# A change to a kernel

A Trainium2 kernel in raw Bass. Each change is traced through the code before it is run; then its result is given, and at the end why.

## The inputs

From the reference program:

~~~python
kernel_name = 'mk_gnn_resnorm_d1_gnn_r32_179265'
_drawn_inputs = setup_inputs
def setup_inputs(seed: int=0):
    np.random.seed(seed)
    _w = jnp.asarray
    def _rec_inputs():
        import jax
        import jax.numpy as jnp
        _gk = jax.random.key(seed)
        x = -0.0003713 + 1 * jax.random.normal(jax.random.fold_in(_gk, 1), (3125, 128), jnp.float32)
        src = jax.random.randint(jax.random.fold_in(_gk, 2), (50000,), 0, 3125, jnp.int32)
        dst = jax.random.randint(jax.random.fold_in(_gk, 3), (50000,), 0, 3125, jnp.int32)
        _o = jnp.argsort(dst, stable=True)
        src = src[_o]
        dst = dst[_o]
        return (x, src, dst)
    x, src, dst = _rec_inputs()
    def _L0_gnn_setup():
        import jax, jax.numpy as jnp
        import numpy as np
        N_NODES = 3125
        N_EDGES = 18750
        H = 128
        NUM_STEPS = 5
        key = jax.random.key(seed)
        ks = jax.random.split(key, 8)
        s = 0.05
        return {'x': jax.random.normal(ks[0], (N_NODES, H), dtype=jnp.float32), 'edge_index': jax.random.randint(ks[1], (2, N_EDGES), 0, N_NODES, dtype=jnp.int64), 'W_msg': jax.random.normal(ks[2], (H, H), dtype=jnp.float32) * s, 'b_msg': jax.random.normal(ks[3], (H,), dtype=jnp.float32) * s, 'W_ih': jax.random.normal(ks[4], (3 * H, H), dtype=jnp.float32) * s, 'W_hh': jax.random.normal(ks[5], (3 * H, H), dtype=jnp.float32) * s, 'b_ih': jax.random.normal(ks[6], (3 * H,), dtype=jnp.float32) * s, 'b_hh': jax.random.normal(ks[7], (3 * H,), dtype=jnp.float32) * s}
    _L0_gnn_all = _L0_gnn_setup()
    _L0_gnn_in = {k: v for k, v in _L0_gnn_all.items() if k in ('W_msg', 'b_msg', 'W_ih', 'W_hh', 'b_ih', 'b_hh')}
    del _L0_gnn_all
    return {'x': x, 'src': src, 'dst': dst, 'L0_gnn_W_msg': _L0_gnn_in['W_msg'], 'L0_gnn_b_msg': _L0_gnn_in['b_msg'], 'L0_gnn_W_ih': _L0_gnn_in['W_ih'], 'L0_gnn_W_hh': _L0_gnn_in['W_hh'], 'L0_gnn_b_ih': _L0_gnn_in['b_ih'], 'L0_gnn_b_hh': _L0_gnn_in['b_hh']}
def setup_inputs(seed=0):
    import zlib
    import numpy as np
    out = dict(_drawn_inputs(seed))
    spreads = {}
    factors = {}
    for name, (base, spread) in spreads.items():
        noise = np.random.default_rng([zlib.crc32(name.encode()), seed]).standard_normal(out[name].shape)
        drawn = base * np.exp(spread * noise) if base else spread * noise
        out[name] = jnp.asarray(drawn.astype(out[name].dtype))
    for name, factor in factors.items():
        out[name] = (out[name] * factor).astype(out[name].dtype)
    return out
~~~

## The kernel

This version passes the check below. Parts that the changes do not touch are left out, as marked.

~~~python
from contextlib import ExitStack
import concourse.bass as bass
from concourse import mybir
ALU = mybir.AluOpType
ACT = mybir.ActivationFunctionType
F32 = mybir.dt.float32
F32R = mybir.dt.float32r
BF16 = mybir.dt.bfloat16
I32 = mybir.dt.int32
U8 = mybir.dt.uint8
P = 128
H = 128
STEPS = 5
EPS = 1e-5
ROUND = 1.5 * 2.0 ** 23
GROUP = 16
RANGES = P // GROUP
PLANES = 3
WIN = 320
HALF = 64
REPEAT = 128
BANKS = 8
BANK = 512
COLS = 5
KEYS = 6
LEGS = 7
HOTS = 3
STAGED = 8
LATE = 4
SLOTS = 10
LINE = 32
LOG_256 = 5.545177444479562
R_BANK, Z_BANK, IN_BANK, HN_BANK = 0, 1, 2, 7
AGG_BANKS = (4, 5)
MSG_BANKS = (3, 6)
COUNT_BANKS = (6, 7)
LATE_BANK = 6
W_BANKS = (6, 5)
X_BANKS = (3, 2)
SLOT_BANKS = (0, 1, 7)
MSG_BANKS_FIRST = (4, 5)
ROWS_BANK, SUM_BANK = 0, 6
SOONER = 4
SPREAD_AT, USE_AT = 7, 9
GATES_AT = 6
BY_ACT = (2, 5, 8, 11)
def gnn_kernel(nc, x, src, dst, w_msg, b_msg, w_ih, w_hh, b_ih, b_hh, out):
    N = x.shape[0]
    E = src.shape[0]
    KT = -(-N // P)
    GT = P // GROUP
    TAIL = N - (KT - 1) * P
    GLAST = -(-TAIL // GROUP)
    KLAST = GLAST * GROUP
    PT = GT // 2
    FULL_PAIRS = (KT - 1) * PT
    PAIRS = KT * PT
    NP = (KT - 1) * P + KLAST
    LW = NP // LEGS
    CW = -(-NP // (PLANES * RANGES * 4)) * 4
    WORDS = RANGES * CW
    WIDE = (LEGS - 1) * LW
    DR = 125
    DW = E // DR
    UNITS = -(-KT // 2)
    PIECES = UNITS
    FB = NP // BANKS
    SIDES = 2
    assert (KT - 1) % 2 == 0 and LW * LEGS == NP <= PLANES * WORDS and LW <= BANK and LW % 2 == 0
    assert DR * DW == E and 2 * KLAST == P and WIN > 2 * REPEAT and WIN == 2 * P + HALF and 2 * HALF == P
    assert PAIRS <= P and GLAST == PT and FB * BANKS == NP
    with ExitStack() as ctx:
        def sb(name, shape, dt):
            return ctx.enter_context(nc.sbuf_tensor(name, shape, dt))
        def sem(name):
            return ctx.enter_context(nc.semaphore(name))
        def lines(size):
            return -(-size // LINE) * LINE
        ARENA = lines(nc.sbuf_base)
        end = [0]
        def at(name, shape, dt, offset):
            size = 1 if dt == U8 else 2 if dt == BF16 else 4
            for n in shape[1:]:
                size *= n
            end[0] = max(end[0], offset + lines(size))
            return nc.alloc_sbuf_tensor_at(name, shape, dt, offset=ARENA + offset)
        class Row:
            def __init__(self, offset):
                self.offset = offset
            def next(self, name, shape, dt):
                size = 2 if dt == BF16 else 4
                for n in shape[1:]:
                    size *= n
                tensor = at(name, shape, dt, self.offset)
                self.offset += lines(size)
                return tensor
        kept = Row(0)
        A = kept.next("A", [P, KT, WORDS], I32)
# ... lines 99 to 104 left out
        AT_WORK = kept.offset
# ... lines 106 to 108 left out
        AT_HOTS = counting.offset
# ... lines 110 to 120 left out
        def work(name):
            return later.next(name, [P, LW], F32)[:, :]
# ... lines 123 to 129 left out
        AT_FIRST_MSG = apart.offset
# ... lines 131 to 138 left out
        w_raw = prep.next("w_raw", [P, 7, P], F32)
        thr_row = prep.next("thr_row", [P, SIDES, PAIRS], F32)
        below = prep.next("below", [P, SIDES, PAIRS], F32)
        row_of = prep.next("row_of", [P, SIDES, DW], I32)
        before_too = prep.next("before_too", [P, DW], F32)
        win_src = prep.next("win_src", [P, SIDES, WIN], I32)
        win_dst = prep.next("win_dst", [P, SIDES, WIN], I32)
        plane = prep.next("plane", [P, SIDES, WIN], F32)
        word = prep.next("word", [P, SIDES, WIN], F32)
        rng = prep.next("rng", [P, SIDES, WIN], I32)
        column = prep.next("column", [P, SIDES, WIN], F32)
        key = prep.next("key", [P, SIDES, WIN], F32)
        apart_key = prep.next("apart_key", [P, SIDES, WIN], F32)
        assert prep.offset <= KT * WORDS * 4
        general = Row(0)
        def gen(name, n, dt=F32):
            return general.next(name, [P, n], dt)[:, :]
# ... lines 156 to 162 left out
        hT = sb("hT", [P, NP], F32)
# ... lines 164 to 166 left out
        small = sb("small", [P, 40], F32)
        assert arena is not None
        PS = ctx.enter_context(nc.psum_tensor("PS", [P, BANKS, BANK], F32))
        bih = small[:, 0:3]
# ... lines 171 to 179 left out
        before = small[0:PAIRS, 17:19]
# ... lines 181 to 189 left out
        pair_place = small[0:PAIRS, 32:33]
        flag = small[0:1, 33:34].bitcast(I32)
        def span(flat, b):
            return flat[:, b * LW:(b + 1) * LW]
        def segments(lo, hi):
            found = []
            while lo < hi:
                a, w = divmod(lo, WORDS)
                n = min(hi - lo, WORDS - w)
                found.append((a, w, w + n, lo))
                lo += n
            return found
        def width(u):
            return min(2, KT - 2 * u)
        def tiles_of(u):
            return slice(2 * u, 2 * u + width(u))
# ... lines 206 to 213 left out
        distance_made, matched_made, repeats_made, matched_summed, flag_set = (
            sem(n) for n in ("distance_made", "matched_made", "repeats_made", "matched_summed", "flag_set"))
        w_turned, w_kept, x_turned, x_kept = (sem(n) for n in ("w_turned", "w_kept", "x_turned", "x_kept"))
        hots_ready, counted, count_kept = sem("hots_ready"), sem("counted"), sem("count_kept")
        stored = [sem("stored0"), sem("stored1")]
# ... lines 219 to 230 left out
        gs_src_in, gs_idle, gs_consts, gs_rows, gs_msg_made, gs_msg_kept, gs_msg_stored = (
            sem(n) for n in ("gs_src_in", "gs_idle", "gs_consts", "gs_rows", "gs_msg_made", "gs_msg_kept", "gs_msg_stored"))
# ... lines 233 to 237 left out
        messages = nc.dram_tensor("messages", (N, H), F32, kind="Internal").ap()
        MU = -(-KT // 4)
        dst_2d = dst.rearrange("(a b) -> a b", b=DW)
        src_2d = src.rearrange("(a b) -> a b", b=DW)
        def by_tile(nodes, tiles, a, z):
            return nodes[a * P:z * P, :].rearrange("(k p) h -> p k h", p=P), tiles[:, a:z, :]
        def last_tile(nodes, tiles):
            return nodes[(KT - 1) * P:N, :], tiles[0:TAIL, KT - 1, :]
        COLS_OF = ((0, 1, 2), (2, 3, 4))
        def sides(p):
            return range(2 if p < FULL_PAIRS else 1)
        def hots(p, side):
            return (2 * p + side if p < FULL_PAIRS else FULL_PAIRS + p) + 1
        def landed(k):
            return 16 * GT * (k // 2 + 1)
        SPREADS = tuple(segments(0, WIDE))
        SPREAD_FOR = tuple(max(i for i, s in enumerate(SPREADS) if s[3] < (j + 1) * LW) + 1 for j in range(LEGS - 1))
        ITEMS = tuple((k, j) for k in range(KT) for j in range(LEGS - 1))
        def items_until(p):
            return max(0, p - USE_AT) * (LEGS - 1) // PT
        CASTS = tuple((k, i) for k in range(KT) for i in range(len(SPREADS)))
        def casts_until(p):
            k, n = divmod(max(0, p - SPREAD_AT), PT)
            return len(SPREADS) * k + min(n, len(SPREADS))
        EARLY = 8
        IN_FIRST = {2: (0,), 4: (1, 2), 6: (3, 4)}
        AT_PIECE = {7: (10,), 8: (11,), 9: (12,)}
        AT_PIECE_FIRST = {1: (5,), 2: (6,), 3: (7,), 6: (8, 9), 7: (10,), 8: (11,), 9: (12,)}
        def leg_of(p):
            return min(p, NP - 1) // LW
        def unit_needs(u):
            return leg_of(2 * P * (u + 1) - 1) + 1
        def late_units(t):
            return range(5 if t == 1 else EARLY + 2, UNITS)
        SEQUENCE = tuple((t, b, e) for t in range(1, STEPS) for b in range(LEGS) for e in range(PIECES))
        SLOT_OF = {at_piece: n for n, at_piece in enumerate(SEQUENCE)}
        MADE, USED = {}, {}
# ... lines 275 to 286 left out
        def slot_free(at_piece):
            n = SLOT_OF[at_piece]
            return USED[SEQUENCE[n - SLOTS]] if n >= SLOTS else None
        def expansions(at_piece):
            t, b, e = at_piece
            for a, w, z, lo in segments(b * LW, (b + 1) * LW):
                o = lo - b * LW
                yield (ring[:, SLOT_OF[at_piece] % SLOTS, 0:width(e), o:o + z - w],
                       A_bytes[:, tiles_of(e), w:z, a])
        ENDS = [0] + [min((b + 1) * LW // P, KT) for b in range(LEGS - 1)] + [KT]
        QUADS = tuple(range(ENDS[b], ENDS[b + 1]) for b in range(LEGS))
        RES_DONE = tuple(ENDS[1:])
        assert all(len(q) <= 4 for q in QUADS)
        def rows(k):
            return KLAST if k == KT - 1 else P
        def msg32(t, i):
            buffer = msg32_first if t == 0 else msg32_later
            return buffer[:, (t * UNITS + i) % 2, :, :]
        def msg_bank(t, i):
            return (MSG_BANKS_FIRST if t == 0 else MSG_BANKS)[(t * UNITS + i) % 2]
        block = ctx.enter_context(nc.Block())
        @block.sync
        def _(sp):
# ... lines 310 to 321 left out
            sp.wait_ge(flag_set, 1)
            fast = sp.value_load(flag, min_val=0, max_val=1)
            with sp.If(fast == 1):
                for p in range(PAIRS):
# ... lines 326 to 348 left out
        def _(pool):
            nc.gpsimd.iota(thr_row[0:DR, :, :].rearrange("p s (k q) -> p s k q", q=PT),
                           pattern=[[P // 2, SIDES], [P, KT], [GROUP, PT]], base=0, channel_multiplier=0,
                           allow_small_or_imprecise_dtypes=True)
            nc.gpsimd.iota(pair_no, pattern=[[0, 1]], base=0, channel_multiplier=1)
# ... lines 354 to 365 left out
            pool.wait_ge(rows_set, 1)
            for s in range(SIDES):
                nc.gpsimd.indirect_dma_start(
                    out=row_of[0:PAIRS, s, :], out_offset=None, in_=dst_2d,
                    in_offset=bass.IndirectOffsetOnAxis(ap=row_i[:, s:s + 1], axis=0)).then_inc(rows_in, 16)
            nc.gpsimd.memset(keyT[:, :, :], 0.0).then_inc(keys_zeroed, 1)
# ... lines 372 to 376 left out
            for data, to, landed_in in ((src_2d, win_src, src_in), (dst_2d, win_dst, win_dst_in)):
                for s in range(SIDES):
                    nc.gpsimd.indirect_dma_start(
                        out=to[0:PAIRS, s, :], out_offset=None, in_=data,
                        in_offset=bass.IndirectOffsetOnAxis(ap=start_i[:, s:s + 1], axis=1)).then_inc(landed_in, 16)
            pool.wait_ge(flag_set, 1)
            fast = pool.value_load(flag, min_val=0, max_val=1)
            with pool.If(fast == 1):
                pool.wait_ge(first_made, LEGS)
# ... lines 386 to 393 left out
            with pool.Else():
# ... lines 395 to 397 left out
                def hold_wait(n):
                    pool.wait_ge(gs_idle, n)
                    nc.gpsimd.tensor_tensor(g_idle[:, 1:2], g_idle[:, 0:1], g_idle[:, 0:1], ALU.add).then_inc(gs_idle, 1)
                nc.gpsimd.memset(g_idle[:, 0:1], 0.0).then_inc(gs_idle, 1)
                with pool.Fori(0, STEPS) as t:
                    pool.wait_ge(gs_msg_stored, t * 32 + (32 + 16))
                    hold_wait(t * (DW + 1) + 1)
                    with pool.Fori(0, DW) as e:
                        pool.wait_ge(gs_index, t * DW + (e + 1))
                        hold_wait(t * (DW + 1) + (e + 2))
                        nc.gpsimd.indirect_dma_start(
                            out=g_edge[0:DR, :], out_offset=None, in_=messages,
                            in_offset=bass.IndirectOffsetOnAxis(ap=g_index[0:DR, :], axis=0)).then_inc(gs_edges_in, 16)
                pool.wait_ge(gs_edges_in, 16 * DW * STEPS)
        @block.tensor
        def _(pe):
            def message(t, u):
# ... lines 415 to 417 left out
                else:
                    pe.wait_ge(x_kept, u // 2 + 1)
                if n_before >= 2:
                    pe.wait_ge(msg32_ready, n_before - 1)
# ... lines 422 to 427 left out
            def turn_nodes(i):
                if i >= 2:
                    pe.wait_ge(x_kept, i - 1)
                for k in range(4 * i, min(4 * i + 4, KT)):
                    n = rows(k)
                    mm = pe.transpose(PS[:, X_BANKS[i % 2], (k % 4) * P:(k % 4) * P + n], y[0:n, k, :], ident[0:n, 0:n])
                mm.then_inc(x_turned, 1)
            def turn_back(g):
                if g >= 2:
                    pe.wait_ge(y_made, g - 1)
                for n, k in enumerate(QUADS[g]):
                    mm = pe.transpose(PS[0:rows(k), MSG_BANKS[g % 2], n * P:(n + 1) * P],
                                      hT[:, k * P:k * P + rows(k)], ident[:, :])
                mm.then_inc(out_turned, 1)
            pe.wait_ge(consts_made, 1)
            pe.wait_ge(below_made, 1)
            for s in range(SIDES):
                mm = pe.matmul(PS[0:PAIRS, ROWS_BANK, s:s + 1], below[0:DR, s, 0:PAIRS], ones[0:DR, :], start=True, stop=True)
            mm.then_inc(rows_counted, 1)
# ... lines 447 to 464 left out
            pe.wait_ge(repeats_made, 1)
            pe.matmul(PS[0:1, SUM_BANK, 0:1], matched, ones[0:PAIRS, :], start=True, stop=False)
            for s in range(SIDES):
                mm = pe.matmul(PS[0:1, SUM_BANK, 0:1], repeats[:, s:s + 1], minus[0:PAIRS, :], start=False, stop=(s == 1))
            mm.then_inc(matched_summed, 1)
            pe.wait_ge(x_in[1], 48)
            pe.wait_ge(flag_set, 1)
            fast = pe.value_load(flag, min_val=0, max_val=1)
            with pe.If(fast == 1):
                def count(p):
                    if p >= 2:
                        pe.wait_ge(count_kept, p - 1)
                    for side in sides(p):
                        pe.wait_ge(hots_ready, hots(p, side))
                        for n, c in enumerate(COLS_OF[side]):
                            mm = pe.matmul(PS[:, COUNT_BANKS[p % 2], side * CW:(side + 1) * CW],
                                           hot_key[:, p % HOTS, :, 3 * side + n], hot_row[:, p % HOTS, c, :],
                                           start=(n == 0), stop=(n == 2))
                    mm.then_inc(counted, 1)
                def both_parts(k, bank, moving):
                    last = 1 if k == KT - 1 else 2
                    for part in range(last):
                        mm = pe.matmul(PS[:, bank, 0:LW], parts[:, k, part, :], moving, start=(k == 0 and part == 0),
                                       stop=(k == KT - 1), skip_group_check=True)
                    return mm
                def wide(k, j):
                    if j == 0:
                        pe.wait_ge(parts_ready, k // 2 + 1)
                    if (k, MSG_BANKS_FIRST[0]) == (0, j):
                        pe.wait_ge(msg32_ready, UNITS)
                    pe.wait_ge(spread_made, k * len(SPREADS) + SPREAD_FOR[j])
                    return both_parts(k, j, spread[:, k % 2, j * LW:(j + 1) * LW])
                def last_leg(k):
                    pe.wait_ge(late_made, k + 1)
                    return both_parts(k, LATE_BANK, late[:, k % LATE, :])
                for p in range(PAIRS):
                    count(p)
                    if 3 + p < -(-KT // 4):
                        turn_nodes(3 + p)
                    if SOONER + p < UNITS:
                        message(0, SOONER + p)
                    for k, j in ITEMS[items_until(p):items_until(p + 1)]:
                        wide(k, j).then_inc(spread_used, 1)
                pe.wait_ge(count_kept, PAIRS)
                to_do = ITEMS[items_until(PAIRS):]
                whole = [(k, j) for k, j in to_do if k == KT - 2]
                for k, j in to_do:
                    if k < KT - 2:
                        wide(k, j).then_inc(spread_used, 1)
                for k in range(KT - 2):
                    last_leg(k).then_inc(late_used, 1)
                for k, j in whole:
                    wide(k, j).then_inc(spread_used, 1)
                last_leg(KT - 2).then_inc(late_used, 1)
                for j in range(LEGS - 1):
                    wide(KT - 1, j).then_inc(first_made, 1)
                last_leg(KT - 1).then_inc(first_made, 1)
                def gates(t, b, units=()):
                    done = t * LEGS + b
                    hb = span(hT[:, :], b)
                    gb = agg[b % 2]
                    if t == 0:
                        gb = span(first[:, :], b)
                        if b == 0:
                            pe.wait_ge(kept_by_act, 2)
                            pe.wait_ge(kept_by_dve, 1)
                        elif b == 1:
                            pe.wait_ge(kept_by_act, 4)
                            pe.wait_ge(kept_by_dve, 3)
                    else:
                        pe.wait_ge(agg_kept, done - LEGS + 1)
                    if done:
                        pe.wait_ge(rz_ready, done)
                    for g, bank in enumerate((R_BANK, Z_BANK)):
                        pe.matmul(PS[:, bank, 0:LW], wT[:, 3 + g, :], hb, start=True, stop=False)
                        mm = pe.matmul(PS[:, bank, 0:LW], wT[:, g, :], gb, start=False, stop=True)
                    mm.then_inc(rz_made, 1)
                    for u in units:
                        message(t + 1, u)
                    if done:
                        pe.wait_ge(pre_ready, done)
                    pe.matmul(PS[:, HN_BANK, 0:LW], wT[:, 5, :], hb, start=True, stop=True)
                    pe.matmul(PS[:, IN_BANK, 0:LW], wT[:, 2, :], gb, start=True, stop=True).then_inc(n_made, 1)
                for b in range(LEGS):
                    gates(0, b, IN_FIRST.get(b, ()))
                def product(t, b, e):
                    at_piece = (t, b, e)
                    pe.wait_ge(*MADE[at_piece])
                    for k in range(2 * e, 2 * e + width(e)):
                        last = 1 if k == KT - 1 else 2
                        for part in range(last):
                            mm = pe.matmul(PS[:, AGG_BANKS[(t * LEGS + b) % 2], 0:LW], parts[:, k, part, :],
                                           ring[:, SLOT_OF[at_piece] % SLOTS, k % 2, :],
                                           start=(k == 0 and part == 0), stop=(k == KT - 1))
                    mm.then_inc(USED[at_piece][0], 1)
                def step(t):
                    last = t == STEPS - 1
                    for b in range(LEGS):
                        banks_used = (t - 1) * LEGS + b
                        if banks_used >= 2:
                            pe.wait_ge(agg_kept, banks_used - 1)
                        for e in range(PIECES):
                            if b == 0:
                                for u in (AT_PIECE_FIRST if t == 1 else AT_PIECE).get(e, ()):
                                    message(t, u)
                                pe.wait_ge(parts_ready, t * UNITS + e + 1)
                            if b > 0 and e == GATES_AT:
                                gates(t, b - 1)
                                if last and b >= 2:
                                    pe.wait_ge(h_ready, t * LEGS + b - 1)
                                    turn_back(b - 2)
                            product(t, b, e)
                            if b == LEGS - 1 and not last and 1 <= e <= EARLY:
                                message(t + 1, e - 1)
                    if not last:
                        message(t + 1, EARLY)
                        message(t + 1, EARLY + 1)
                    gates(t, LEGS - 1)
                for t in range(1, STEPS):
                    step(t)
                for g in (LEGS - 2, LEGS - 1):
                    pe.wait_ge(h_ready, (STEPS - 1) * LEGS + g + 1)
                    turn_back(g)
            with pe.Else():
                for i in range(3, -(-KT // 4)):
                    turn_nodes(i)
                pe.wait_ge(gs_consts, 1)
                pe.wait_ge(h_ready, BANKS)
                with pe.Fori(0, STEPS) as t:
                    pe.wait_ge(h_ready, t * BANKS + BANKS)
                    for u in range(MU):
                        pe.wait_ge(gs_msg_kept, t * MU + (u + 1))
                        for k in range(4 * u, min(4 * u + 4, KT)):
                            n = rows(k)
                            mm = pe.matmul(PS[0:n, 0, (k % 4) * H:(k % 4 + 1) * H], hT[:, k * P:k * P + n], wT[:, 6, :],
                                           start=True, stop=True)
                        mm.then_inc(gs_msg_made, 1)
                    pe.wait_ge(gs_msg_kept, t * MU + (MU + 1))
                    for r in range(BANKS):
                        pe.matmul(PS[:, r, 0:FB], g_zero, g_iota[:, 0:FB], start=True, stop=False, skip_group_check=True)
                    with pe.Fori(0, DW) as e:
                        pe.wait_ge(gs_edges_in, t * (16 * DW) + e * 16 + 16)
                        pe.wait_ge(gs_hot, t * DW + (e + 1))
                        for r in range(BANKS):
                            mm = pe.matmul(PS[:, r, 0:FB], g_edge[0:DR, :], g_hot[0:DR, r * FB:(r + 1) * FB],
                                           start=False, stop=False, skip_group_check=True)
                        mm.then_inc(gs_used, 1)
                    for r in range(BANKS):
                        mm = pe.matmul(PS[:, r, 0:FB], g_zero, g_iota[:, 0:FB], start=False, stop=True,
                                       skip_group_check=True)
                    mm.then_inc(gs_summed, 1)
                    pe.wait_ge(gs_agg_kept, t + 1)
                    for b in range(BANKS):
                        hb, gb = hT[:, b * FB:(b + 1) * FB], g_agg[:, b * FB:(b + 1) * FB]
                        pe.wait_ge(h_ready, t * BANKS + (BANKS + b))
                        for g in range(2):
                            pe.matmul(PS[:, 2 + g, 0:FB], wT[:, 3 + g, :], hb, start=True, stop=False)
                            pe.matmul(PS[:, 2 + g, 0:FB], wT[:, g, :], gb, start=False, stop=True)
                        pe.matmul(PS[:, 4, 0:FB], wT[:, 5, :], hb, start=True, stop=True)
                        pe.matmul(PS[:, 5, 0:FB], wT[:, 2, :], gb, start=True, stop=True).then_inc(gs_gates_made, 1)
                pe.wait_ge(h_ready, STEPS * BANKS + BANKS)
                for g in range(LEGS):
                    turn_back(g)
        @block.scalar
        def _(act):
            act.dma_start(w_raw[:, 6, :], w_msg).then_inc(w_in, 16)
            act.dma_start(w_raw[:, 0:3, :], w_ih.rearrange("(g p) h -> p g h", p=P)).then_inc(w_in, 16)
            act.dma_start(w_raw[:, 3:6, :], w_hh.rearrange("(g p) h -> p g h", p=P)).then_inc(w_in, 16)
            act.dma_start(bmsg[:, :], bass.AP(tensor=b_msg.tensor, offset=b_msg.offset,
                                              ap=[[0, P], [1, H]])).then_inc(b_in, 16)
            with nc.allow_non_contiguous_dma(reason="biases to partitions, 384 numbers each"):
                act.dma_start(bih, b_ih.rearrange("(g p) -> p g", p=P)).then_inc(b_in, 16)
                act.dma_start(bhh, b_hh.rearrange("(g p) -> p g", p=P)).then_inc(b_in, 16)
            act.wait_ge(w_turned, 1)
            nc.scalar.activation(wT[:, 0:4, :], PS[:, W_BANKS[0], :].rearrange("p (g h) -> p g h", g=4), ACT.Copy)
            nc.scalar.activation(wT[:, 4:7, :], PS[:, W_BANKS[1], 0:3 * P].rearrange("p (g h) -> p g h", g=3),
                                 ACT.Copy).then_inc(w_kept, 1)
            def keep_nodes(i):
                lo, hi = 4 * i * P, min(4 * (i + 1) * P, NP)
                act.wait_ge(x_turned, i + 1)
                nc.scalar.activation(hT[:, lo:hi], PS[:, X_BANKS[i % 2], 0:hi - lo], ACT.Copy).then_inc(x_kept, 1)
            def high_part(t, u):
                act.wait_ge(msg32_ready, t * UNITS + u + 1)
                if width(u) == 2:
                    nc.scalar.activation(parts[:, 2 * u:2 * u + 2, 0, :], msg32(t, u), ACT.Copy).then_inc(high_ready, 1)
                else:
                    nc.scalar.activation(parts[0:KLAST, KT - 1, 0, :], msg32(t, u)[0:KLAST, 0, :], ACT.Copy)
                    nc.scalar.activation(parts[KLAST:P, KT - 1, 1, :], msg32(t, u)[KLAST:P, 0, :],
                                         ACT.Copy).then_inc(high_ready, 1)
            def deviation(groups):
                for g in groups:
                    a, z = QUADS[g][0], QUADS[g][-1] + 1
                    act.wait_ge(quad_made, g + 1)
                    if z == KT:
                        nc.scalar.activation(std[0:KLAST, z - 1, 0:1], mv[0:KLAST, z - 1, 1:2], ACT.Sqrt, bias=eps[0:KLAST, :])
                        z -= 1
                    nc.scalar.activation(std[:, a:z, 0], mv[:, a:z, 1], ACT.Sqrt, bias=eps).then_inc(std_made, 1)
            for i in range(3):
                keep_nodes(i)
            for u in range(SOONER):
                high_part(0, u)
            act.wait_ge(slots_turned, 1)
            nc.scalar.activation(valT[:, :], PS[:, SLOT_BANKS[0], 0:COLS * PAIRS], ACT.Exp, scale=LOG_256).then_inc(slots_kept, 1)
            act.wait_ge(slots_turned, 2)
            nc.scalar.activation(rowT[:, :], PS[:, SLOT_BANKS[1], 0:COLS * PAIRS], ACT.Copy).then_inc(slots_kept, 1)
            act.wait_ge(consts_made, 3)
            act.wait_ge(slots_made, 3)
            nc.scalar.activation(apart_key[0:PAIRS, :, :], key[0:PAIRS, :, :], ACT.Abs, bias=key_mid[0:PAIRS, :]).then_inc(distance_made, 1)
            act.wait_ge(keys_zeroed, 1)
            act.wait_ge(slots_turned, 3)
            turned = PS[:, SLOT_BANKS[2], 0:COLS * PAIRS].rearrange("p (c n) -> p c n", c=COLS)
            for s in range(SIDES):
                full, half = 4 * s, slice(s * HALF, (s + 1) * HALF)
                nc.scalar.activation(keyT[:, :, full:full + 2].rearrange("p n c -> p c n"), turned[:, 3 * s:3 * s + 2, :], ACT.Copy)
                last = nc.scalar.activation(keyT[half, :, 2 + s], turned[half, 2, :], ACT.Copy)
            last.then_inc(slots_kept, 1)
            act.wait_ge(distance_made, 1)
            nc.scalar.activation(apart_key[0:PAIRS, :, :], apart_key[0:PAIRS, :, :], ACT.Sign, scale=-1.0, bias=key_far[0:PAIRS, :],
                                 accum_out=matched).then_inc(matched_made, 1)
            act.wait_ge(flag_set, 1)
            fast = act.value_load(flag, min_val=0, max_val=1)
            with act.If(fast == 1):
                def keep_count(p):
                    k, q = divmod(p, PT)
                    if k >= 2 and q == 0:
                        act.wait_ge(stored[k % 2], landed(k - 2))
                    act.wait_ge(counted, p + 1)
                    n = len(sides(p))
                    nc.scalar.activation(stage[:, p % STAGED, 0:n, :],
                                         PS[:, COUNT_BANKS[p % 2], 0:n * CW].rearrange("p (s w) -> p s w", s=n),
                                         ACT.Copy).then_inc(count_kept, 1)
                def spread_bytes(k, i):
                    a, w, z, lo = SPREADS[i]
                    if i == 0:
                        act.wait_ge(stored[k % 2], landed(k))
                        if k >= 2:
                            act.wait_ge(spread_used, (LEGS - 1) * (k - 1))
                    nc.scalar.activation(spread[:, k % 2, lo:lo + z - w], A_bytes[:, k, w:z, a], ACT.Copy).then_inc(spread_made, 1)
# ... lines 703 to 715 left out
                def keep_agg(t, b):
                    done = (t - 1) * LEGS + b
                    act.wait_ge(agg_made, done + 1)
                    if b >= 2 or t >= 2:
                        act.wait_ge(n_made, done + LEGS - 1)
                    nc.scalar.activation(agg[b % 2], PS[:, AGG_BANKS[(t * LEGS + b) % 2], 0:LW], ACT.Copy).then_inc(agg_kept, 1)
                def sigmoids(t, b):
                    done = t * LEGS + b
                    act.wait_ge(rz_made, done + 1)
                    if done:
                        act.wait_ge(n_half, done)
                    nc.scalar.activation(gate_r, PS[:, R_BANK, 0:LW], ACT.Sigmoid, bias=brz[:, 0:1])
                    if done >= 2:
                        act.wait_ge(zd_made, done - 1)
                    nc.scalar.activation(gate_z[done % 2], PS[:, Z_BANK, 0:LW], ACT.Sigmoid, bias=brz[:, 1:2]).then_inc(rz_ready, 1)
                def candidate(t, b):
                    done = t * LEGS + b
                    act.wait_ge(pre_ready, done + 1)
                    if done:
                        act.wait_ge(h_ready, done)
                    nc.scalar.activation(cand, pre_n, ACT.Tanh, bias=bih[:, 2:3]).then_inc(cand_ready, 1)
                def expand(t, b, e):
                    at_piece = (t, b, e)
                    if slot_free(at_piece):
                        act.wait_ge(*slot_free(at_piece))
                    for to, data in expansions(at_piece):
                        last = nc.scalar.activation(to, data, ACT.Copy)
                    last.then_inc(made_by_act, 1)
# ... lines 744 to 807 left out
            nodes, tile = last_tile(out, y)
            act.dma_start(nodes, tile).then_inc(out_stored_too, 16)
            act.wait_ge(out_stored_too, 16)
        @block.vector
        def _(dve):
            order = [0]
            def link(ins):
                order[0] += 1
                ins.then_inc(prep_chain, 1)
                dve.wait_ge(prep_chain, order[0])
            def message(t, u):
                w = width(u)
                n_before = t * UNITS + u
                dve.wait_ge(msg_made, n_before + 1)
                if n_before >= 2:
                    dve.wait_ge(parts_ready, n_before - 1)
                nc.vector.tensor_tensor(msg32(t, u)[:, 0:w, :],
                                        PS[:, msg_bank(t, u), 0:w * H].rearrange("p (k h) -> p k h", k=w),
                                        bmsg[:, :].unsqueeze(1).to_broadcast([P, w, H]),
                                        ALU.add).then_inc(msg32_ready, 1)
            def low_part(t, u):
                dve.wait_ge(high_ready, t * UNITS + u + 1)
                if width(u) == 2:
                    nc.vector.tensor_tensor(parts[:, 2 * u:2 * u + 2, 1, :], msg32(t, u),
                                            parts_f32[:, 2 * u:2 * u + 2, 0, :], ALU.subtract).then_inc(parts_ready, 1)
                else:
                    nc.vector.tensor_tensor(parts[KLAST:P, KT - 1, 0, :], msg32(t, u)[KLAST:P, 0, :],
                                            parts_f32[KLAST:P, KT - 1, 1, :], ALU.subtract).then_inc(parts_ready, 1)
            def both(t, units):
                for u in units:
                    if u == units[0]:
                        message(t, u)
                    if u < units[-1]:
                        message(t, u + 1)
                    low_part(t, u)
            def statistics(g):
                a, z = QUADS[g][0], QUADS[g][-1] + 1
                dve.wait_ge(out_turned, g + 1)
                if z == KT:
                    nc.vector.tensor_tensor(y[0:KLAST, z - 1, :], y[0:KLAST, z - 1, :],
                                            PS[0:KLAST, MSG_BANKS[g % 2], (z - 1 - a) * P:(z - a) * P], ALU.add)
                    z -= 1
                nc.vector.tensor_tensor(y[:, a:z, :], y[:, a:z, :],
                                        PS[:, MSG_BANKS[g % 2], 0:(z - a) * P].rearrange("p (k h) -> p k h", h=P),
                                        ALU.add).then_inc(y_made, 1)
                dve.wait_ge(y_made, g + 1)
                for k in QUADS[g]:
                    last = nc.vector.bn_stats(stats[0:rows(k), k, :], y[0:rows(k), k, :])
                last.then_inc(stats_made, 1)
                dve.wait_ge(stats_made, g + 1)
                for k in QUADS[g]:
                    last = nc.vector.bn_aggr(mv[0:rows(k), k, :], stats[0:rows(k), k, :])
                last.then_inc(quad_made, 1)
            def norm(groups):
                for g in groups:
                    a, z = QUADS[g][0], QUADS[g][-1] + 1
                    dve.wait_ge(std_made, g + 1)
                    if z == KT:
                        nc.vector.reciprocal(rstd[0:KLAST, z - 1, 0:1], std[0:KLAST, z - 1, 0:1])
                        z -= 1
                    nc.vector.reciprocal(rstd[:, a:z, 0], std[:, a:z, 0]).then_inc(rstd_made, 1)
                    dve.wait_ge(rstd_made, g + 1)
                    for k in QUADS[g]:
                        n = rows(k)
                        nc.vector.tensor_scalar(y[0:n, k, :], y[0:n, k, :], mv[0:n, k, 0:1], rstd[0:n, k, 0:1],
                                                ALU.subtract, ALU.mult).then_inc(res_made, 1)
            dve.wait_ge(consts_made, 1)
            link(nc.vector.tensor_scalar(pair_tile, pair_no, 2, None, ALU.logical_shift_right))
            link(nc.vector.scalar_tensor_tensor(out=thr[:, 0:1], in0=pair_tile, scalar=float(P // 2), in1=pair_place,
                                                op0=ALU.mult, op1=ALU.add))
            link(nc.vector.tensor_scalar(thr[:, 1:2], thr[:, 0:1], float(P // 2), None, ALU.add))
            dve.wait_ge(dst_in, 16)
            link(nc.vector.tensor_copy(first_dst_f, first_dst))
            nc.vector.tensor_scalar(below[0:DR, :, :], thr_row[0:DR, :, :], first_dst_f, None, ALU.is_gt).then_inc(below_made, 1)
            dve.wait_ge(rows_counted, 1)
            link(nc.vector.tensor_scalar(row_f, PS[0:PAIRS, ROWS_BANK, 0:SIDES], -1.0, 0.0, ALU.add, ALU.max))
            nc.vector.tensor_copy(row_i, row_f).then_inc(rows_set, 1)
            dve.wait_ge(b_in, 48)
            nc.vector.tensor_tensor(brz, bih[:, 0:2], bhh[:, 0:2], ALU.add)
            dve.wait_ge(rows_in, 32)
            for s in range(SIDES):
                last = nc.vector.tensor_scalar(before_too[0:PAIRS, :], row_of[0:PAIRS, s, :], thr[:, s:s + 1], 0.0,
                                               ALU.is_lt, ALU.add, accum_out=before[:, s:s + 1])
                link(last)
            link(nc.vector.scalar_tensor_tensor(out=start_f, in0=row_f, scalar=float(DW), in1=before,
                                                op0=ALU.mult, op1=ALU.add))
            nc.vector.tensor_scalar(start_i, start_f, float(E - WIN), None, ALU.min).then_inc(starts_set, 1)
            both(0, range(SOONER))
            nodes, groups_dst = win_src[0:PAIRS, :, :], win_dst[0:PAIRS, :, :]
            planes, words, ranges, columns, keys = (t[0:PAIRS, :, :] for t in (plane, word, rng, column, key))
            dve.wait_ge(src_in, 32)
            link(nc.vector.tensor_scalar(planes, nodes, -(WORDS - 1) / 2, 1.0 / WORDS, ALU.add, ALU.mult))
            nc.vector.tensor_scalar(planes, planes, ROUND, ROUND, ALU.add, ALU.subtract).then_inc(slots_made, 1)
            dve.wait_ge(slots_made, 1)
            link(nc.vector.scalar_tensor_tensor(out=words, in0=planes, scalar=-float(WORDS), in1=nodes, op0=ALU.mult, op1=ALU.add))
            link(nc.vector.tensor_scalar(ranges, words, -(CW - 1) / 2, 1.0 / CW, ALU.add, ALU.mult))
            nc.vector.scalar_tensor_tensor(out=columns, in0=ranges, scalar=-float(CW), in1=words,
                                           op0=ALU.mult, op1=ALU.add).then_inc(slots_made, 1)
            dve.wait_ge(win_dst_in, 32)
            for s in range(SIDES):
                link(nc.vector.tensor_scalar(key[0:PAIRS, s, :], win_dst[0:PAIRS, s, :], thr[:, s:s + 1], float(RANGES),
                                             ALU.subtract, ALU.mult))
            nc.vector.scalar_tensor_tensor(out=keys, in0=ranges, scalar=1.0, in1=keys,
                                           op0=ALU.add, op1=ALU.add).then_inc(slots_made, 1)
            for s in range(SIDES):
                last = nc.vector.scalar_tensor_tensor(out=word[0:PAIRS, s, 0:WIN - REPEAT], in0=win_dst[0:PAIRS, s, REPEAT:WIN],
                                                      scalar=0.0, in1=win_dst[0:PAIRS, s, 0:WIN - REPEAT], op0=ALU.add,
                                                      op1=ALU.is_equal, accum_out=repeats[:, s:s + 1])
            last.then_inc(repeats_made, 1)
            dve.wait_ge(matched_summed, 1)
            nc.vector.tensor_scalar(flag, PS[0:1, SUM_BANK, 0:1], float(2 * E - PAIRS * SIDES * WIN), None,
                                    ALU.is_equal).then_inc(flag_set, 1)
            dve.wait_ge(slots_kept, 3)
            dve.wait_ge(lines_made, 1)
            dve.wait_ge(flag_set, 1)
            fast = dve.value_load(flag, min_val=0, max_val=1)
            with dve.If(fast == 1):
                def one_hots(p):
                    if p >= HOTS:
                        dve.wait_ge(counted, p - HOTS + 1)
                    nc.vector.tensor_tensor(hot_key[:, p % HOTS, :, :], iota_key,
                                            keyT[:, p, :].unsqueeze(1).to_broadcast([P, P, KEYS]), ALU.is_equal)
                    for side in sides(p):
                        for c in (COLS_OF[0], COLS_OF[1][1:])[side]:
                            n = c * PAIRS + p
                            last = nc.vector.tensor_scalar(hot_row[:, p % HOTS, c, :], iota_row, rowT[:, n:n + 1],
                                                           valT[:, n:n + 1], ALU.is_equal, ALU.mult)
                        last.then_inc(hots_ready, 1)
                for p in range(PAIRS):
                    one_hots(p)
                    if 1 <= p < 1 + UNITS - SOONER:
                        message(0, SOONER + p - 1)
                    if 2 <= p < 2 + UNITS - SOONER:
                        low_part(0, SOONER + p - 2)
                dve.wait_ge(counted, PAIRS)
                for k in range(KT):
                    dve.wait_ge(stored[k % 2], landed(k))
                    if k >= LATE:
                        dve.wait_ge(late_used, k - LATE + 1)
                    a, w, z, lo = segments(WIDE, NP)[0]
                    nc.vector.tensor_copy(late[:, k % LATE, :], A_bytes[:, k, w:z, a]).then_inc(late_made, 1)
                for bank in (1, 4, LATE_BANK):
                    dve.wait_ge(first_made, bank + 1)
                    nc.vector.tensor_copy(first[:, bank * LW:(bank + 1) * LW], PS[:, bank, 0:LW]).then_inc(kept_by_dve, 1)
                def before_tanh(t, b):
                    done = t * LEGS + b
                    dve.wait_ge(n_made, done + 1)
                    dve.wait_ge(rz_ready, done + 1)
                    if done:
                        dve.wait_ge(h_ready, done)
                    nc.vector.scalar_tensor_tensor(out=pre_n, in0=PS[:, HN_BANK, 0:LW], scalar=bhh[:, 2:3], in1=gate_r,
                                                   op0=ALU.add, op1=ALU.mult).then_inc(n_half, 1)
                    dve.wait_ge(n_half, done + 1)
                    nc.vector.tensor_tensor(pre_n, PS[:, IN_BANK, 0:LW], pre_n, ALU.add).then_inc(pre_ready, 1)
                def less_cand(t, b):
                    dve.wait_ge(cand_ready, t * LEGS + b + 1)
                    nc.vector.tensor_tensor(diff, span(hT[:, :], b), cand, ALU.subtract).then_inc(d_made, 1)
                def times_z(t, b):
                    done = t * LEGS + b
                    dve.wait_ge(d_made, done + 1)
                    nc.vector.tensor_tensor(diff, gate_z[done % 2], diff, ALU.mult).then_inc(zd_made, 1)
                def new_h(t, b):
                    dve.wait_ge(zd_made, t * LEGS + b + 1)
                    nc.vector.tensor_tensor(span(hT[:, :], b), cand, diff, ALU.add).then_inc(h_ready, 1)
                def after_tanh(t, b):
                    less_cand(t, b)
                    times_z(t, b)
                    new_h(t, b)
                for b in range(LEGS):
                    before_tanh(0, b)
                    for u in IN_FIRST.get(b, ()):
                        message(1, u)
                    after_tanh(0, b)
                    for u in IN_FIRST.get(b, ()):
                        low_part(1, u)
                def step(t):
                    last = t == STEPS - 1
                    both(t, late_units(t))
                    for b in range(1, LEGS - 1):
                        before_tanh(t, b - 1)
                        after_tanh(t, b - 1)
                        if last and b >= 2:
                            statistics(b - 2)
                    b = LEGS - 1
                    if last:
                        before_tanh(t, b - 1)
                        after_tanh(t, b - 1)
                        statistics(b - 2)
                        norm(range(LEGS - 3))
                    else:
                        both(t + 1, range(5))
                        before_tanh(t, b - 1)
                        message(t + 1, 5)
                        message(t + 1, 6)
                        low_part(t + 1, 5)
                        less_cand(t, b - 1)
                        message(t + 1, 7)
                        low_part(t + 1, 6)
                        times_z(t, b - 1)
                        low_part(t + 1, 7)
                        new_h(t, b - 1)
                        both(t + 1, range(EARLY, EARLY + 2))
                    before_tanh(t, b)
                    after_tanh(t, b)
                for t in range(1, STEPS):
                    step(t)
                for g in (LEGS - 2, LEGS - 1):
                    statistics(g)
                norm(range(LEGS - 3, LEGS))
            with dve.Else():
                dve.wait_ge(gs_src_in, 32)
                nc.vector.tensor_copy(g_row[0:DR, :], g_src[0:DR, :]).then_inc(gs_rows, 1)
                dve.wait_ge(gs_rows, 1)
                dve.wait_ge(gs_consts, 1)
                dve.sem_inc(gs_used, 1)
                dve.sem_inc(gs_msg_kept, 1)
                dve.sem_inc(gs_msg_stored, 16)
                with dve.Fori(0, STEPS) as t:
                    for u in range(MU):
                        w = min(4, KT - 4 * u)
                        dve.wait_ge(gs_msg_made, t * MU + (u + 1))
# ... lines 1029 to 1035 left out
                    with dve.Fori(0, DW) as e:
                        dve.wait_ge(gs_used, t * DW + (e + 1))
                        nc.vector.tensor_copy(g_index[0:DR, :], g_dst[0:DR, bass.ds(e, 1)]).then_inc(gs_index, 1)
                        nc.vector.tensor_scalar(g_hot[0:DR, :], g_iota[0:DR, :], g_row[0:DR, bass.ds(e, 1)], None,
                                                ALU.is_equal).then_inc(gs_hot, 1)
                    for b in range(BANKS):
# ... lines 1042 to 1057 left out
_INS = ['x', 'src', 'dst', 'L0_gnn_W_msg', 'L0_gnn_b_msg', 'L0_gnn_W_ih', 'L0_gnn_W_hh', 'L0_gnn_b_ih', 'L0_gnn_b_hh']
def kernel(**inputs):
# ... lines 1060 to 1065 left out
    for name in _INS:
        a = _np.ascontiguousarray(inputs[name])
        arrays[f"in_{name}"] = a
        args.append(nc.dram_tensor(f"in_{name}", a.shape, _mybir.dt.from_np(a.dtype), kind="ExternalInput").ap())
    args.append(nc.dram_tensor("out", inputs['x'].shape, _mybir.dt.float32, kind="ExternalOutput").ap())
# ... lines 1071 to 1074 left out
~~~

## The check

Each version is built for the chip and then run in the instruction-level simulator with its race detector on. The run must end, and the outputs must be finite and agree with the reference within bounds. A version can fail by a data race, a semaphore race, a deadlock, NaN or inf, wrong values, a read of memory that it has not written, or a refusal by the build. The simulator fills memory that was never written with NaN and refuses most reads of bytes that still belong to an earlier tile.

## Change 1, to the kernel above

~~~diff
--- before.py
+++ after.py
@@ -588,6 +588,7 @@
             with pe.Else():
                 for i in range(3, -(-KT // 4)):
                     turn_nodes(i)
+                pe.wait_ge(x_kept, -(-KT // 4))
                 pe.wait_ge(gs_consts, 1)
                 pe.wait_ge(h_ready, BANKS)
                 with pe.Fori(0, STEPS) as t:
@@ -915,7 +916,7 @@
                                                       op1=ALU.is_equal, accum_out=repeats[:, s:s + 1])
             last.then_inc(repeats_made, 1)
             dve.wait_ge(matched_summed, 1)
-            nc.vector.tensor_scalar(flag, PS[0:1, SUM_BANK, 0:1], float(2 * E - PAIRS * SIDES * WIN), None,
+            nc.vector.tensor_scalar(flag, PS[0:1, SUM_BANK, 0:1], float(2 * E - PAIRS * SIDES * WIN + 1), None,
                                     ALU.is_equal).then_inc(flag_set, 1)
             dve.wait_ge(slots_kept, 3)
             dve.wait_ge(lines_made, 1)
~~~

### Trace

1. Hunks.
 - Hunk 1 (PE, `Else` arm): adds `pe.wait_ge(x_kept, -(-KT // 4))` after `turn_nodes(3..)`. It touches the semaphore x_kept, and orders against hT and the X_BANKS 3 and 2.
 - Hunk 2 (DVE): the constant compared into `flag` rises by 1. It touches `flag` and the branch chosen by all engines.

2. Numbers. N=3125, KT=25, TAIL=53, GLAST=4, KLAST=64, NP=3136, LW=448, FB=392, PT=4, PAIRS=100, DW=400, MU=7.
 The old constant is 100000-64000=36000; the new one is 36001. A sum of 36000 matched the old one, so the flag becomes 0. Both are exact in fp32. Every engine reads the same flag after `flag_set`, so all five take `Else`. The output now comes from the general path, which is a full computation and not a stub.

3. Can the new wait be met? -(-25//4)=7. `keep_nodes(i)` adds one each; ACT does i=0..2 before the branch, giving 3. The printed `turn_nodes(6)` already waits for 5, so ACT must keep turning nodes in its arm. That arm (lines 744 to 807) is left out. The message product needs all of hT, whose last columns come from i=6. PE issues `x_turned` for i=6 before the new wait, so no cycle appears: ACT needs x_turned 7, and PE has given it.

4. What does the wait order? i=5 uses bank 2 and i=6 bank 3; the zeroing matmuls write every bank r, and messages read hT. x_kept is attached to the ACT copy itself, so 7 means the copies completed. The Trainium skill's PSUM page says an increment on the producing instruction is the completion signal. Both bank reuse and hT reads are closed by this line alone.

5. Are the other PSUM banks free on entry? Banks 0, 1 and 7 were read by ACT into valT, rowT and keyT before the Sign activation that feeds `matched`. PE multiplies `matched` before `matched_summed`, which precedes `flag_set`; PE's own wait on matched_made would be in left-out lines 447-464. ScalarE is strict FIFO. Banks 4 and 5 were read by `both(0, range(SOONER))`, earlier on DVE than flag_set. Bank 6 was read by the flag instruction. Entry is ordered on the printed chain.

6. Do the general buffers, placed by `Row(0)`, cover live prep bytes? A takes 25*1056*4=105600 bytes and prep fits in it. Reads of win_*, key and apart_key end before matched_summed or are on DVE before flag_set; the general writers' exact lines are partly left out. Pool's visible arm follows flag_set.

7. Edge loop. t=0,e=0: DVE needs gs_used 1, supplied by the token; it makes g_index and g_hot. Pool needs gs_index 1 and gathers; PE needs gs_edges_in 16 and gs_hot 1, then gs_used becomes 2. e=200: DVE needs 201, the token plus 200 uses. e=399: needs 400. t=1,e=0: needs 401. Each reuse of g_index, g_edge and g_hot follows the matmul of the edge before.

8. Can another increment meet `gs_used >= 1`? PE's first increment needs gs_hot, which follows the token, so no. gs_idle: memset gives 1, the outer hold_wait asks 1, e=0 asks 2, e=399 asks 401 and leaves 402; t=1 asks 402. Consistent.

9. Message loop. gs_msg_kept holds token 1; u=0 asks 1, u=6 asks 7, then 8 before bank 0 is zeroed; t=1,u=0 asks 8. gs_msg_stored: 16 by token plus two stores of 16 gives 48, the value Pool awaits at t=0; t=4 asks 176=16+5*32. A gather therefore waits for both full stores.

10. Accumulation. Each bank gets a start=True zero matmul over 0:392, setting its bits; edges and the closing zero matmul use start=False, and nothing else writes there until `gs_summed`. 392 fp32 is 1568 bytes, inside one bank. The four starts in bank 0 for messages overwrite disjoint columns, so clearing bits loses nothing.

11. Gates. Banks 2..5 are reused for b after h_ready t*8+8+b, so the previous block is finished. t=4,b=7 asks 47; the end asks 48. `turn_back` then uses banks 3 and 6 with y_made pacing. DVE's and ACT's arms for these (1042-1057, 744-807) are left out.

12. Forecast. No printed line yields a fault. The riskiest new access is PE writing banks 2 and 3 and reading hT after `keep_nodes(5)` and `(6)`; the added `x_kept` wait closes it. The remaining doubt is in the unprinted halves of the general path and the long run of 2000 gathers. A pass is the likelier result.

Verdict before the run: it passes the check (chance of passing: 71 in 100).

### Result

The version passed the check.

## Why change 1 passed

A near version failed with a data race:

~~~text
RaceCondition: Single-core race (core 0)
READ(hT) without proper synchronization with prior op WRITE(hT) which is Activation instruction #26, but this READ is only synchronized with Activation instructions through #25.
Prior Instruction I-6464 : ACT Activation wait:S[x_turned]>=6 out=[dt.float32@hT_set+2560:[[3136, 128], [1, 512]]] in=[dt.float32@PS_set+1024:[[4096, 128], [1, 512]], 0, 1, 0] func=ActivationFunctionType.Copy  update:S[x_kept]++1
[cut]
~~~

From that version to this one:

~~~diff
--- before.py
+++ after.py
@@ -589,4 +589,5 @@
                 for i in range(3, -(-KT // 4)):
                     turn_nodes(i)
+                pe.wait_ge(x_kept, -(-KT // 4))
                 pe.wait_ge(gs_consts, 1)
                 pe.wait_ge(h_ready, BANKS)
~~~

With the constant in the `flag` instruction raised by one, all engines take the general arm. The easiest place to break is there: PE reads `hT` for the messages while ACT may still be copying the last turned nodes into it.

`turn_nodes(6)` waits only for `x_kept` 5, which covers `keep_nodes(0)` to `keep_nodes(4)`. The copies for i=5 and i=6 fill columns 2560 to 3071 and 3072 to 3135. The added `pe.wait_ge(x_kept, -(-KT // 4))` asks for 7. Each `x_kept` increment is attached to its ACT copy, and the Trainium skill's PSUM page makes such an increment a completion signal.

The near version lacks only this line. Its message names ACT's write of `hT` at offset 2560, waiting for `x_turned` 6 and reading PSUM at offset 1024, bank 2: that is `keep_nodes(5)`. The reader was synchronized one activation short, through #25. The reader is not named; likely it is the general arm's message matmul on tile 20. On that reading, the run shows that `gs_consts`, `h_ready` and `gs_msg_kept` did not order that read.

In the fast arm, which the kernel before the change took, `message` has its own `pe.wait_ge(x_kept, u // 2 + 1)`, reaching 7 at u=12.

The trace in hindsight. The forecast was right. Step 4 decided it: i=5 in bank 2, i=6 in bank 3, and `hT` read afterwards, closed by the added wait. The near run confirms the `hT` half at i=5; its printed message says nothing of the bank half or of i=6.

The recounts agree: 36000, seven units, 105600 bytes, 48 and 176 for `gs_msg_stored`, 47 and 48 for `h_ready`, 2000 gathers.

Steps 3, 5, 6 and 11 leaned on left-out ACT, PE and DVE lines and mostly said so; step 9's "two stores of 16" also lies in left-out lines. The pass settles, in the simulator, that ACT reaches 7 and that the general arm ends with right values. It settles nothing about the chip.

To carry over. When a changed condition sends a kernel down its other branch, check that every buffer filled by a double-buffered producer is waited for to its last trip there: a bank-reuse wait such as `x_kept` 5 leaves the final two copies uncovered.
